# A change to a kernel

A Trainium2 kernel in raw Bass. Each change is traced through the code before it is run; then its result is given, and at the end why.

## The inputs

From the reference program:

~~~python
kernel_name = 'mk_adaln_ffn_d1_seqx_r8_d5fad7'
~~~

The reference program's inputs, by name, type and shape:

~~~text
x: float32 [16, 128, 128]
cond_64: float32 [16, 64]
mask_BxS_bf1: bool [16, 128]
L0_cond_g_norm: float32 [128]
L0_cond_Wq: float32 [128, 1024]
L0_cond_Wkv: float32 [128, 128]
L0_cond_q_scale: float32 [64]
L0_cond_k_scale: float32 [64]
L0_cond_null_attn_bias: float32 [16]
L0_cond_w0: float32 [1, 128]
L0_cond_b0: float32 [128]
L0_cond_g0: float32 [128]
L0_cond_w1: float32 [128, 128]
L0_cond_b1: float32 [128]
L0_cond_g1: float32 [128]
L0_cond_w2: float32 [128, 16]
L0_cond_b2: float32 [16]
L0_cond_Wout: float32 [1024, 128]
L0_cond_g_out: float32 [128]
L0_ffn_sg: float32 [352, 128]
L0_ffn_su: float32 [352, 128]
L0_ffn_sd: float32 [128, 352]
L0_ffn_rg: float32 [7, 352, 128]
L0_ffn_ru: float32 [7, 352, 128]
L0_ffn_rd: float32 [7, 128, 352]
L0_ffn_wr: float32 [7, 128]
L0_ffn_rb: float32 [7]
~~~

## The kernel

This version passes the check below. Parts that the changes do not touch are left out, as marked.

~~~python
from contextlib import ExitStack
import concourse.bass as bass
from concourse import mybir
ALU = mybir.AluOpType
ACT = mybir.ActivationFunctionType
AX_X = mybir.AxisListType.X
F32 = mybir.dt.float32
F32R = mybir.dt.float32r
I32 = mybir.dt.int32
U32 = mybir.dt.uint32
P = 128
NEG = -1e30
EPS = 1e-5
NORM_GUARD_SQ = 1e-24
RSQRT_MAGIC = float(0x5F3759DF)
def need(eng, sem, value):
    if not isinstance(value, int) or value > 0:
        eng.wait_ge(sem, value)
def adaln_ffn_kernel(nc: bass.Bass, x, cond, mask, g_norm, wq, wkv, q_scale, k_scale, null_bias, w0, b0, g0,
                     w1, b1, g1, w2, b2, wout, g_out, shared_gate, shared_up, shared_down, routed_gate, routed_up, routed_down, router_w, router_bias, out):
    NB, S, D = x.shape
    H = null_bias.shape[0]
    DH = cond.shape[1]
    HD = H * DH
    NE, I, _ = routed_gate.shape
    assert S == P and D == P and 2 * DH == P
    SCALE = 8.0
    KEYS = S + 1
    VW = DH + 1
    HC = 4
    NCH = H // HC
    QT = HD // P
    HALF = QT // 2
# ... lines 34 to 44 stand in the diff
    SHARE_AT, DEST_AT, ROW = D, D + 1, D + 2
    NOWHERE = 1 << 20
    RING = 4
    LAPS = (TILES - NB - RING) // RING
    ctx = ExitStack()
    with ctx:
        def sb(name, shape, dt=F32):
            return ctx.enter_context(nc.sbuf_tensor(name, shape, dt))
        def sem(name):
            return ctx.enter_context(nc.semaphore(name))
        def shared(tile, at, *shape, parts=P):
            n = 1
            for k in shape:
                n *= k
            dims = " ".join(f"d{k}" for k in range(len(shape)))
            return tile[0:parts, at:at + n].rearrange(f"p ({dims}) -> p {dims}", **{f"d{k}": v for k, v in enumerate(shape)})
        bank = [ctx.enter_context(nc.psum_tensor(f"bank{i}", [P, 512], F32)) for i in range(8)]
        bias_dram = nc.dram_tensor("bias_rows", (H, P, 2 * P), F32, kind="Internal").ap()
        sent_dram = nc.dram_tensor("sent_rows", (ROUTED * P, ROW), F32, kind="Internal").ap()
        result_dram = nc.dram_tensor("result_rows", (TOP * NB * S, D), F32, kind="Internal").ap()
        ident = sb("ident", [P, P])
        xs = sb("xs", [P, NB, D])
        xn = sb("xn", [P, NB, D])
        xnT = sb("xnT", [P, NB * S])
        wq_sb = sb("wq_sb", [P, HD])
        wkv_sb = sb("wkv_sb", [P, 2 * DH])
        wo_sb = sb("wo_sb", [P, QT, D])
        gcol = sb("gcol", [P, 1])
        kq = sb("kq", [P, 3, DH])
        stat = sb("stat", [P, 8, 32])
        kraw = sb("kraw", [P, NB + 1, DH])
        KB = sb("KB", [P, NB, 2, KEYS])
        V1 = sb("V1", [P, NB, VW])
        NV = sb("NV", [NULL_ROWS, H, VW], F32R)
        bias = sb("bias", [P, H, KEYS])
        biasm_space = sb("biasm_space", [P, 2 * H * KEYS])
        BIASM_FREE = 2 * ICH * IC + 2 * ICH * P
        biasm = shared(biasm_space, 0, 2, H, KEYS)
        kdup = shared(biasm_space, 0, NB + 1, 2, DH)
        madd = sb("madd", [P, NB, KEYS])
        b2r = sb("b2r", [P, H])
        nullb = sb("nullb", [P, H])
        w2_sb = sb("w2_sb", [P, H])
# ... lines 88 to 91 left out
        hrev = sb("hrev", [P, H])
        hrevT = sb("hrevT", [H, 2 * P])
        q_space = sb("q_space", [P, 2 * QT * P])
        qT = shared(q_space, 0, 2, QT * P)
        mlp_w = shared(q_space, 0, 1, P)
        mlp_r = shared(q_space, P, 5, P)
        hA = shared(q_space, 6 * P, P)
        hB = shared(q_space, 7 * P, P)
        sq = sb("sq", [P, QT * P])
        mask_u8 = sq[:, 0:NB * S // 4].bitcast(mask.dtype).rearrange("p (b s) -> p b s", b=NB)
        hsel = sb("hsel", [P, QT, H])
        rn = sb("rn", [P, 2, H])
        norm_in = sb("norm_in", [P, 2, 32])
        p_space = sb("p_space", [P, 2 * H * KEYS])
        Pb = shared(p_space, 0, 2, H, KEYS)
        squares = shared(p_space, 0, NB, D)
        ksq = shared(p_space, H * KEYS, NB + 1, DH)
        null_v = shared(p_space, 0, H, VW, parts=NULL_ROWS)
        mx = sb("mx", [P, 2, H])
        pT = sb("pT", [P, 2, HC * P])
        pnT = sb("pnT", [NULL_ROWS, P], F32R)
        pn3 = sb("pn3", [P, NULL_ROWS // H, H], F32R)
        inv_den = sb("inv_den", [P, HC])
        o_space = sb("o_space", [P, 2 * HD])
        o_sb = shared(o_space, 0, 2, HD)
        draw = shared(o_space, 0, 2, ICH * IC)
        oT_space = sb("oT_space", [P, 2 * QT * P])
        oT = shared(oT_space, 0, 2, QT * P)
        graw = shared(oT_space, 0, 2, 2, ICH, D, parts=IC)
        y_sb = xn
        send = (shared(p_space, 0, NB, ROW), shared(biasm_space, BIASM_FREE, NB, ROW))
        GH = sb("GH", [P, E, 2, I], F32R)
        GL = sb("GL", [P, E, 2, I], F32R)
        DT = sb("DT", [IC, E, ICH, D])
# ... lines 126 to 128 left out
        act_sb = shared(sq, 0, 2, I)
        h_sb = shared(biasm_space, 0, 2, ICH * IC)
        hT = shared(biasm_space, 2 * ICH * IC, 2, ICH * P, parts=IC)
        router_sb = sb("router_sb", [NE, D])
# ... lines 133 to 156 left out
        before = shared(q_space, 2 * P, P)
# ... lines 158 to 171 left out
        bias_stored, bias_loaded, out_stored = sem("bias_stored"), sem("bias_loaded"), sem("out_stored")
        const_made, pool_step, dve_step, act_step, pe_step = (sem(n) for n in (
            "const_made", "pool_step", "dve_step", "act_step", "pe_step"))
        mask_made, null_made, null_split, pn_high, pn_split = (sem(n) for n in (
            "mask_made", "null_made", "null_split", "pn_high", "pn_split"))
        expert_turned, expert_high, expert_low, expert_down = (sem(n) for n in (
# ... lines 178 to 195 left out
        (mlp_normed, mlp_active, mlp_turned, mlp_kept, mlp_made, hrev_made, w_scaled, x_centred, x_squared, x_normed,
         x_turned, xT_kept, kv_made, k_kept, k_squared, k_normed, k_turned, kT_kept, y_centred, y_squared,
         y_turned, yT_kept, router_turned, router_kept, logits_made, gap_made, gap_exped) = (sem(n) for n in (
             "mlp_normed mlp_active mlp_turned mlp_kept mlp_made hrev_made w_scaled x_centred x_squared x_normed "
             "x_turned xT_kept kv_made k_kept k_squared k_normed k_turned kT_kept y_centred y_squared "
             "y_turned yT_kept router_turned router_kept logits_made gap_made gap_exped").split())
        block = ctx.enter_context(nc.Block())
        def spread(ap, n):
            return ap.unsqueeze(2).to_broadcast([ap.shape[0], ap.shape[1], n])
        def row(v, n=P):
            return bass.AP(v.tensor, v.offset, [[0, n], [1, v.shape[-1]]])
        def run_steps(eng, step):
            for t in range(PEEL):
                step(t, t % 2, lambda k, t=t: 0 <= t - k < NB)
            with eng.Fori(0, (NB - PEEL) // 2) as i:
# ... lines 211 to 214 left out
        def run_tiles(eng, step):
# ... lines 216 to 220 left out
            with eng.Fori(0, NB // RING - 1) as i:
# ... lines 222 to 225 left out
            with eng.Fori(0, LAPS) as i:
# ... lines 227 to 230 left out
        def load_expert(sp, e, p):
            full = (ICH - 1) * IC
            if isinstance(e, int) and e == 0:
                ups, down = (shared_gate, shared_up), shared_down
            else:
                ups = tuple(w[bass.ds(e - 1, 1), :, :].rearrange("a i d -> (a i) d") for w in (routed_gate, routed_up))
                down = routed_down[bass.ds(e - 1, 1), :, :].rearrange("a h i -> (a h) i")
            for k, src in enumerate(ups):
                sp.dma_start(graw[:, p, k, 0:ICH - 1, :],
# ... lines 240 to 266 stand in the diff
            def load_rows(r, m):
                sp.dma_start(rows_in[:, m, :], sent_dram[bass.ds(r * P, P), :]).then_inc(rows_loaded[m], 16)
            sp.wait_ge(rows_sent, 16 * TOP * NB)
            for r in range(RING):
                load_rows(r, r)
            with sp.Fori(0, (ROUTED - RING) // RING) as i:
                for m in range(RING):
                    sp.wait_ge(dest_kept, RING * i + (m + 1))
                    load_rows(RING * i + (RING + m), m)
            for r in range(ROUTED - ROUTED % RING, ROUTED):
                sp.wait_ge(dest_kept, r - RING + 1)
                load_rows(r, r % RING)
            for m in range(RING):
                sp.wait_ge(result_sent[m], 16 * (ROUTED // RING + (m < ROUTED % RING)))
            for g in range(NB // 4):
                for k in range(TOP):
                    sp.dma_start(result_in[k][:, 4 * g:4 * g + 4, :],
                                 result_dram[(k * NB + 4 * g) * P:(k * NB + 4 * g + 4) * P, :].rearrange(
                                     "(b p) d -> p b d", p=P)).then_inc(result_loaded[g], 16)
            for g in range(NB // 4):
                sp.wait_ge(fin_made, g + 1)
                sp.dma_start(out[4 * g:4 * g + 4, :, :].rearrange("b s d -> s b d"),
                             xs[:, 4 * g:4 * g + 4, :]).then_inc(out_stored, 16)
            sp.wait_ge(out_stored, 16 * (NB // 4))
        @block.gpsimd
        def _(pool):
            done = 0
            def own(ins):
                nonlocal done
                done += 1
                ins.then_inc(pool_step, 1)
                pool.wait_ge(pool_step, done)
            own(nc.gpsimd.memset(ident[:, :], 0.0))
            nc.gpsimd.affine_select(out=ident[:, :], in_=ident[:, :], compare_op=ALU.not_equal, fill=1.0, base=0,
                                    pattern=[[-1, P]], channel_multiplier=1).then_inc(const_made, 1)
            own(nc.gpsimd.memset(hsel[:, :, :], 1.0))
            own(nc.gpsimd.affine_select(out=hsel[:, :, :], in_=hsel[:, :, :], compare_op=ALU.is_ge, fill=0.0, base=0,
                                        pattern=[[2 * DH, QT], [-DH, H]], channel_multiplier=1))
            nc.gpsimd.affine_select(out=hsel[:, :, :], in_=hsel[:, :, :], compare_op=ALU.is_ge, fill=0.0, base=DH - 1,
                                    pattern=[[-2 * DH, QT], [DH, H]], channel_multiplier=-1).then_inc(const_made, 1)
            nc.gpsimd.iota(pos[:, :], pattern=[[0, 1]], base=P - 1, channel_multiplier=-1,
                           allow_small_or_imprecise_dtypes=True).then_inc(const_made, 1)
            nc.gpsimd.iota(iota7[:, :], pattern=[[1, NE]], base=0, channel_multiplier=0,
                           allow_small_or_imprecise_dtypes=True).then_inc(const_made, 1)
            nc.gpsimd.memset(V1[:, :, DH:VW], 1.0).then_inc(const_made, 1)
            nc.gpsimd.memset(draw[:, :, I:ICH * IC], 0.0).then_inc(const_made, 1)
            nc.gpsimd.memset(KB[:, :, :, :], 0.0).then_inc(const_made, 1)
            nc.gpsimd.memset(hrevT[:, P:2 * P], NEG).then_inc(const_made, 1)
            nc.gpsimd.memset(fill_row[:, 0:DEST_AT], 0.0).then_inc(const_made, 1)
            nc.gpsimd.memset(madd[:, :, S:KEYS], 0.0).then_inc(const_made, 1)
            nc.gpsimd.memset(null_v[:, :, DH:VW], 1.0).then_inc(const_made, 1)
            nc.gpsimd.memset(NV[:, :, :].bitcast(F32), 0.0).then_inc(const_made, 1)
            nc.gpsimd.memset(pn3[:, :, :].bitcast(F32), 0.0).then_inc(const_made, 1)
            nc.gpsimd.memset(fill_row[:, DEST_AT:ROW].bitcast(I32), NOWHERE).then_inc(const_made, 1)
            nc.gpsimd.iota(iota_tile[:, :], pattern=[[1, ROUTED]], base=0, channel_multiplier=0,
                           allow_small_or_imprecise_dtypes=True).then_inc(const_made, 1)
            nc.gpsimd.iota(dest[:, :, :], pattern=[[NB * S, TOP], [S, NB]], base=0, channel_multiplier=1).then_inc(const_made, 1)
# ... lines 324 to 329 stand in the diff
                rows = slice(at, at + H)
                nc.gpsimd.affine_select(out=null_v[rows, :, :], in_=null_v[rows, :, :], compare_op=ALU.is_equal, fill=0.0,
                                        base=0, pattern=[[-1, H], [0, VW]], channel_multiplier=1).then_inc(null_made, 1)
            pool.wait_ge(mask_made, 2)
            pool.wait_ge(k_turned, NB // 4 + 1)
            pool.wait_ge(bias_loaded, 16)
            pool.wait_ge(dma_mlp, 16 * MLP_DMAS)
            def step(t, p, on):
                for c in range(NCH):
                    heads = slice(c * HC, (c + 1) * HC)
                    if on(1):
                        pool.wait_ge(maxed, NCH * (t - 1) + c + 1)
                        v = Pb[:, 1 - p, heads, :]
                        nc.gpsimd.tensor_tensor(v, v, spread(mx[:, 1 - p, heads], KEYS),
                                                ALU.subtract).then_inc(shifted, 1)
                    if on(0):
                        nc.gpsimd.tensor_tensor(biasm[:, p, heads, :], bias[:, heads, :],
                                                madd[:, bass.ds(t, 1), :].to_broadcast([P, HC, KEYS]),
                                                ALU.add).then_inc(biasm_made, 1)
# ... lines 349 to 358 left out
            for k, made in ((0, send0_made), (1, send1_made)):
                pool.wait_ge(made, 3)
                for b in range(NB):
                    nc.gpsimd.indirect_dma_start(
                        out=sent_dram[:, :], out_offset=bass.IndirectOffsetOnAxis(ap=row_index[:, k, b:b + 1], axis=0),
                        in_=send[k][:, b, :], in_offset=None).then_inc(rows_sent, 16)
            def send_result(r, m):
                pool.wait_ge(down_kept, r + (NB + 1))
                nc.gpsimd.indirect_dma_start(
                    out=result_dram[:, :], out_offset=bass.IndirectOffsetOnAxis(ap=dest_ring[:, m:m + 1], axis=0),
                    in_=result[:, m, :], in_offset=None, bounds_check=TOP * NB * S - 1,
# ... lines 370 to 372 left out
        def keep_expert(act, e):
            for k in range(2):
                act.wait_ge(expert_turned, 3 * e + k + 1)
                nc.scalar.activation(GH[:, bass.ds(e, 1), k, :].rearrange("p a i -> p (a i)"), bank[4 + k][:, 0:I],
                                     ACT.Copy).then_inc(expert_high, 1)
            act.wait_ge(expert_turned, 3 * e + 3)
            nc.scalar.activation(DT[:, bass.ds(e, 1), :, :].rearrange("p a c d -> p (a c d)"),
                                 bank[6][0:IC, 0:ICH * P], ACT.Copy).then_inc(expert_down, 1)
        @block.scalar
        def _(act):
            act.dma_start(mask_u8[:, :, :], bass.AP(mask.tensor, 0, [[0, P], [S, NB], [1, S]])).then_inc(dma_mask, 16)
            for k, v in enumerate((b0, g0, b1, g1)):
                act.dma_start(mlp_r[:, k, :], row(v)).then_inc(dma_mlp, 16)
            act.dma_start(mlp_r[:, 4, :], row(w0[0, :])).then_inc(dma_mlp, 16)
            act.dma_start(mlp_w[:, 0, :], w1).then_inc(dma_mlp, 16)
            act.dma_start(w2_sb[:, :], w2).then_inc(dma_mlp, 16)
            act.dma_start(b2r[:, :], row(b2)).then_inc(dma_mlp, 16)
            act.dma_start(nullb[:, :], row(null_bias)).then_inc(dma_mlp, 16)
# ... lines 391 to 414 stand in the diff
                    if on(0):
                        half = slice(c * HALF * P, (c + 1) * HALF * P)
                        act.wait_ge(q_made, 2 * t + c + 1)
                        need(act, scored, NCH * (t - 1))
                        nc.scalar.activation(qT[:, p, half], bank[4][:, :], ACT.Copy).then_inc(q_kept, 1)
                        act.wait_ge(q_kept, 2 * t + c + 1)
                        need(act, sumsq_made, t)
                        nc.scalar.activation(sq[:, half], qT[:, p, half], ACT.Square).then_inc(q_squared, 1)
                def exp(c, back=1):
# ... lines 424 to 427 left out
                def keep_pn():
                    if on(2):
                        act.wait_ge(pn_turned, t - 1)
                        need(act, mixed, NCH * (t - 2))
                        nc.scalar.activation(pnT[:, :], bank[7][0:NULL_ROWS, 0:P], ACT.Copy).then_inc(pn_kept, 1)
                def keep_pT(c):
                    if on(2):
                        n = NCH * (t - 2) + c
                        act.wait_ge(p_turned, n + 1)
                        need(act, mixed, n - 1)
                        nc.scalar.activation(pT[:, c % 2, :], bank[5][:, :], ACT.Copy).then_inc(p_kept, 1)
                def keep_oT(c):
                    if on(3):
                        act.wait_ge(o_turned, 2 * (t - 3) + c + 1)
                        need(act, y_made, t - 3)
# ... lines 443 to 459 left out
            nc.scalar.activation(squares[:, :, :], y_sb[:, :, :], ACT.Square).then_inc(y_squared, 1)
# ... lines 461 to 464 left out
            nc.scalar.activation(send[1][:, :, 0:D], send[0][:, :, 0:D], ACT.Copy).then_inc(send1_made, 1)
            act.wait_ge(gap_made, 1)
            nc.scalar.activation(share[:, 1, :], share[:, 3, :], ACT.Exp).then_inc(gap_exped, 1)
            def step(u, m, lap, kind):
                if kind(3):
                    n = u - 3
                    act.wait_ge(h_turned, n + 1)
                    need(act, down_made, n - 1)
                    nc.scalar.activation(hT[:, (m - 3) % 2, :], bank[4 + (m - 3) % 2][0:IC, 0:ICH * P],
                                         ACT.Copy).then_inc(hT_kept, 1)
                if kind(0):
                    need(act, up_made, u - 1)
                    if kind(0) == "shared":
                        src = YT[:, bass.ds(u * P, P)]
# ... lines 479 to 482 left out
                if kind(1):
                    n = u - 1
                    act.wait_ge(gate_made, n + 1)
                    need(act, h_made, n - 1)
                    nc.scalar.activation(act_sb[:, (m - 1) % 2, :], bank[2 * ((m - 1) % 2)][:, 0:I], ACT.Silu).then_inc(silu_made, 1)
            run_tiles(act, step)
        @block.vector
        def _(dve):
            done = 0
            def own(ins):
                nonlocal done
                done += 1
                ins.then_inc(dve_step, 1)
                dve.wait_ge(dve_step, done)
            def rsqrt(y, v, tmp, own):
                own(nc.vector.tensor_scalar(tmp.bitcast(I32), v.bitcast(I32), 1, None, ALU.logical_shift_right))
                own(nc.vector.tensor_scalar(y.bitcast(I32), tmp.bitcast(I32), -1.0, RSQRT_MAGIC, ALU.mult, ALU.add))
                for k in range(3):
                    own(nc.vector.tensor_tensor(tmp, y, y, ALU.mult))
                    own(nc.vector.scalar_tensor_tensor(tmp, tmp, -0.5, v, ALU.mult, ALU.mult))
                    last = nc.vector.scalar_tensor_tensor(y, tmp, 1.5, y, ALU.add, ALU.mult)
# ... lines 504 to 509 stand in the diff
                own(nc.vector.bn_stats(bst[:, :], hA[:, :]))
                own(nc.vector.bn_aggr(bmv[:, :], bst[:, :]))
                own(nc.vector.tensor_scalar(brs[:, 0:1], bmv[:, 1:2], EPS, None, ALU.add))
# ... lines 513 to 562 stand in the diff
            own(nc.vector.tensor_scalar(vk, vk, NORM_GUARD_SQ, None, ALU.max))
            own(rsqrt(rk, vk, tk, own))
            own(nc.vector.tensor_tensor(kraw[:, :, :], kraw[:, :, :], spread(rk, DH), ALU.mult))
            for k in range(2):
# ... lines 567 to 572 stand in the diff
                    rows = slice(k * DH, (k + 1) * DH)
                    last = nc.vector.tensor_copy(KB[rows, 4 * g:4 * g + 4, k, 0:S],
                                                 bank[g % 4][rows, :].rearrange("p (b n) -> p b n", b=4))
                last.then_inc(kT_kept, 1)
            dve.wait_ge(k_turned, NB // 4 + 1)
            for k in range(2):
# ... lines 579 to 596 stand in the diff
                    if on(1):
                        n = NCH * (t - 1) + c
                        dve.wait_ge(scored, n + 1)
                        dve.wait_ge(biasm_made, n + 1)
                        if c == 0:
                            dve.wait_ge(rnorm_made, t)
                            need(dve, p_turned, NCH * (t - 2))
                            need(dve, pn_split, t - 2)
                            need(dve, shifted, NCH * (t - 2))
                        for k in range(HC):
                            h = c * HC + k
                            src = bank[2 * (c % 2) + k // 2][:, (k % 2) * KEYS:(k % 2 + 1) * KEYS]
                            last = nc.vector.scalar_tensor_tensor(Pb[:, q, h, :], src, rn[:, q, h:h + 1],
                                                                  biasm[:, q, h, :], ALU.mult, ALU.add)
                        last.then_inc(biased, 1)
                        dve.wait_ge(biased, n + 1)
                        nc.vector.tensor_reduce(mx[:, q, c * HC:(c + 1) * HC], Pb[:, q, c * HC:(c + 1) * HC, :],
                                                AX_X, ALU.max).then_inc(maxed, 1)
                def split_pn():
                    if on(2):
                        dve.wait_ge(exped, NCH * (t - 1))
                        need(dve, pn_turned, t - 2)
                        nc.vector.tensor_copy(pn3[:, 0, :], Pb[:, p, :, S]).then_inc(pn_high, 1)
                        dve.wait_ge(pn_high, t - 1)
                        nc.vector.tensor_copy(pn3[:, 2, :], pn3[:, 0, :].bitcast(F32))
                        nc.vector.tensor_tensor(pn3[:, 4, :], Pb[:, p, :, S], pn3[:, 0, :].bitcast(F32),
                                                ALU.subtract).then_inc(pn_split, 1)
                def keep_o(c):
                    if on(2):
                        n = NCH * (t - 2) + c
                        dve.wait_ge(mixed, n + 1)
                        av = bank[6][:, 0:HC * VW].rearrange("p (h d) -> p h d", h=HC)
                        need(dve, o_kept, n)
                        nc.vector.reciprocal(inv_den[:, :], av[:, :, DH]).then_inc(den_made, 1)
                        dve.wait_ge(den_made, n + 1)
                        if c == 0:
                            need(dve, o_turned, 2 * (t - 3))
                        nc.vector.tensor_tensor(o_sb[:, p, c * HC * DH:(c + 1) * HC * DH].rearrange("p (h d) -> p h d", h=HC),
                                                av[:, :, 0:DH], spread(inv_den[:, :], DH), ALU.mult).then_inc(o_kept, 1)
                def keep_y():
                    if on(4):
                        dve.wait_ge(y_made, t - 3)
                        nc.vector.tensor_copy(y_sb[:, bass.ds(t - 4, 1), :].rearrange("p a d -> p (a d)"),
                                              bank[7][:, 0:D]).then_inc(y_kept, 1)
                def norms():
                    if on(0):
# ... lines 643 to 650 left out
                        rsqrt(rn[:, p, :], norm_in[:, 0, 0:H], norm_in[:, 1, 0:H], link).then_inc(rnorm_made, 1)
# ... lines 652 to 667 left out
            nc.vector.tensor_tensor(y_sb[:, :, :], y_sb[:, :, :], spread(ma, D), ALU.subtract).then_inc(y_centred, 1)
# ... lines 669 to 673 left out
            nc.vector.tensor_tensor(send[0][:, :, 0:D], send[0][:, :, 0:D], gor[:, :].unsqueeze(1).to_broadcast([P, NB, D]),
                                    ALU.mult).then_inc(send0_made, 1)
# ... lines 676 to 691 left out
            nc.vector.tensor_tensor(load[:, :, :], chosen[:, 0, :, :], chosen[:, 1, :, :], ALU.add).then_inc(load_made, 1)
            nc.vector.tensor_tensor(share[:, 3, :], best[:, 1, :], best[:, 0, :], ALU.subtract).then_inc(gap_made, 1)
# ... lines 694 to 728 left out
            nc.vector.tensor_tensor(send[1][:, :, SHARE_AT], share[:, 2, :], share[:, 1, :], ALU.mult).then_inc(send1_made, 1)
            own(nc.vector.tensor_tensor(passed[:, :, :], spread(iota_tile[:, :], NE - 1),
                                        ends[:, 0:NE - 1].unsqueeze(1).to_broadcast([P, ROUTED, NE - 1]), ALU.is_ge))
            own(nc.vector.tensor_reduce(tile_float[:, :], passed[:, :, :], AX_X, ALU.add))
            nc.vector.tensor_scalar(tile_expert[:, RING:RING + ROUTED], tile_float[:, :], 1.0, None, ALU.add).then_inc(table_made, 1)
            own(nc.vector.memset(h_sb[:, :, I:ICH * IC], 0.0))
            def step(u, m, lap, kind):
                if kind(0):
# ... lines 737 to 740 left out
                    else:
                        src = YT[:, bass.ds(u * P, P)]
                    dve.wait_ge(yh_made, u + 1)
                    nc.vector.tensor_tensor(yl[:, m % 2, :], src, yh[:, m % 2, :].bitcast(F32), ALU.subtract).then_inc(yl_made, 1)
                    if kind(0) == "routed":
                        nc.vector.tensor_copy(share_of[:, bass.ds(r, 1)], rows_in[:, m, SHARE_AT:DEST_AT])
                        nc.vector.tensor_copy(dest_of[:, bass.ds(r, 1)], rows_in[:, m, DEST_AT:ROW].bitcast(U32)).then_inc(dest_kept, 1)
                if kind(1):
# ... lines 749 to 751 left out
                    need(dve, h_turned, n - 1)
                    up = bank[2 * q + 1][:, 0:I]
                    if kind(1) == "shared":
                        ins = nc.vector.tensor_tensor(h_sb[:, q, 0:I], act_sb[:, q, :], up, ALU.mult)
                    else:
                        dve.wait_ge(dest_kept, n - NB + 1)
                        ins = nc.vector.scalar_tensor_tensor(h_sb[:, q, 0:I], act_sb[:, q, :], share_of[:, bass.ds(n - NB, 1)],
                                                             up, ALU.mult, ALU.mult)
                    ins.then_inc(h_made, 1)
                if kind(3):
                    n, q = u - 3, (m - 3) % RING
                    dve.wait_ge(down_made, n + 1)
                    if kind(3) == "shared":
                        xb = xs[:, bass.ds(n, 1), :].rearrange("p a d -> p (a d)")
                        nc.vector.tensor_tensor(xb, bank[7][:, 0:D], xb, ALU.add).then_inc(down_kept, 1)
                    else:
                        lap_n = lap - (1 if m < 3 else 0)
                        need(dve, result_sent[q], 16 * (lap_n - NB // RING))
                        nc.vector.tensor_copy(result[:, q, :], bank[7][:, 0:D])
                        nc.vector.tensor_copy(dest_ring[:, q:q + 1], dest_of[:, bass.ds(n - NB, 1)]).then_inc(down_kept, 1)
            run_tiles(dve, step)
            dve.wait_ge(down_kept, TILES)
            for g in range(NB // 4):
                dve.wait_ge(result_loaded[g], 16 * TOP)
                xg = xs[:, 4 * g:4 * g + 4, :]
                own(nc.vector.tensor_tensor(xg, xg, result_in[0][:, 4 * g:4 * g + 4, :], ALU.add))
                nc.vector.tensor_tensor(xg, xg, result_in[1][:, 4 * g:4 * g + 4, :], ALU.add).then_inc(fin_made, 1)
        @block.tensor
        def _(pe):
            def turn(out, in_):
                n = in_.shape[0]
# ... lines 783 to 797 stand in the diff
                if b % 4 == 3:
                    last.then_inc(x_turned, 1)
            pe.wait_ge(w_scaled, 2)
            for b in range(NB):
                if b % 4 == 0:
                    pe.wait_ge(xT_kept, b // 4 + 1)
# ... lines 804 to 809 stand in the diff
                    pe.wait_ge(kT_kept, 1)
# ... lines 811 to 838 stand in the diff
                q = 1 - p
                if isinstance(t, int) and t > NB:
                    pe.wait_ge(y_kept, t - 4)
                def scores(c):
                    if on(1):
                        n = NCH * (t - 1) + c
                        pe.wait_ge(q_kept, 2 * t)
                        need(pe, biased, n - 1)
                        for k in range(2):
                            tile = 2 * c + k
                            last = mm(bank[2 * (c % 2) + k][:, 0:2 * KEYS], qT[:, q, tile * P:(tile + 1) * P],
                                      KB[:, bass.ds(t - 1, 1), :, :].rearrange("p a k n -> p (a k n)"), True, True)
                        last.then_inc(scored, 1)
                def queries(c):
                    if on(0):
                        if c == 0:
                            need(pe, oT_kept, 2 * (t - 3))
                        else:
                            pe.wait_ge(q_kept, 2 * t + 1)
                        for k in range(HALF):
                            tile = c * HALF + k
                            last = mm(bank[4][:, k * P:(k + 1) * P], wq_sb[:, tile * P:(tile + 1) * P],
                                      xnT[:, bass.ds(t * P, P)], True, True)
                        last.then_inc(q_made, 1)
                def turn_pn():
                    if on(2):
                        pe.wait_ge(pn_split, t - 1)
                        need(pe, rnorm_made, min(t, NB) if isinstance(t, int) else t)
                        turn(bank[7][0:NULL_ROWS, 0:P], pn3[:, :, :].rearrange("p a h -> p (a h)").bitcast(F32)).then_inc(pn_turned, 1)
                def turn_p(c):
                    if on(2):
                        n = NCH * (t - 2) + c
                        pe.wait_ge(exped, n + 1)
                        need(pe, p_kept, n)
                        for k in range(HC):
                            last = turn(bank[5][:, k * P:(k + 1) * P], Pb[:, p, c * HC + k, 0:S])
                        last.then_inc(p_turned, 1)
                def mix(c):
                    if on(2):
# ... lines 878 to 880 left out
                        need(pe, o_kept, n)
                        mm(bank[6][:, 0:HC * VW], pnT[:, :],
                           NV[:, c * HC:(c + 1) * HC, :].rearrange("p h d -> p (h d)"), True, False)
                        for k in range(HC):
                            last = mm(bank[6][:, k * VW:(k + 1) * VW], pT[:, c % 2, k * P:(k + 1) * P],
                                      V1[:, bass.ds(t - 2, 1), :].rearrange("p a d -> p (a d)"), False, k == HC - 1)
# ... lines 887 to 934 left out
            turn(bank[4][:, 0:NE], router_sb[:, :]).then_inc(router_turned, 1)
# ... lines 936 to 953 left out
            def step(u, m, lap, kind):
# ... lines 955 to 958 left out
                if kind(0) == "routed":
# ... lines 960 to 962 left out
                    turn(bank[6][:, 0:P], rows_in[:, m, 0:D]).then_inc(tile_turned, 1)
# ... lines 964 to 1015 left out
~~~

## The check

Each version is built for the chip and then run in the instruction-level simulator with its race detector on. The run must end, and the outputs must be finite and agree with the reference within bounds. A version can fail by a data race, a semaphore race, a deadlock, NaN or inf, wrong values, a read of memory that it has not written, or a refusal by the build. The simulator fills memory that was never written with NaN and refuses most reads of bytes that still belong to an earlier tile.

## Change 1, to the kernel above

~~~diff
--- before.py
+++ after.py
@@ -34,11 +34,12 @@
     STAGES = 4
     PEEL = 4
     CHAIN = 11
-    SMALL_DMAS, MLP_DMAS, EXPERT_DMAS = 4, 13, 5
+    SMALL_DMAS, MLP_DMAS, EXPERT_DMAS = 4, 12, 5
     NULL_ROWS = 5 * H
     ICH = 3
     IC = -(-I // ICH)
     E = NE + 1
+    BIAS_AFTER = 6
     TOP = 2
     ROUTED = (TOP * NB * S + NE * (P - 1)) // P
     TILES = NB + ROUTED
@@ -240,27 +241,27 @@
                              src[0:full, :].rearrange("(c p) d -> p c d", p=IC)).then_inc(dma_expert[p], 16)
                 sp.dma_start(graw[0:I - full, p, k, ICH - 1, :], src[full:I, :]).then_inc(dma_expert[p], 16)
             sp.dma_start(draw[:, p, 0:I], down).then_inc(dma_expert[p], 16)
+        def spread_bias(sp):
+            sp.wait_ge(hrev_made, 1)
+            sp.dma_start(bias_dram, hrevT[:, :].unsqueeze(1).to_broadcast([H, P, 2 * P])).then_inc(bias_stored, 16)
+            sp.wait_ge(bias_stored, 16)
+            sp.dma_start(bias[:, :, 0:S], bass.AP(bias_dram.tensor, P - 1, [[2 * P - 1, P], [2 * P * P, H], [1, S]])).then_inc(bias_loaded, 16)
         @block.sync
         def _(sp):
             sp.dma_start(xs[:, :, :], x.rearrange("b s d -> s b d")).then_inc(dma_x, 16)
+            sp.dma_start(wkv_sb[:, :], wkv).then_inc(dma_wq, 16)
             sp.dma_start(wq_sb[:, :], wq).then_inc(dma_wq, 16)
-            sp.dma_start(wkv_sb[:, :], wkv).then_inc(dma_wq, 16)
             sp.dma_start(gcol[:, :], g_norm.rearrange("(p a) -> p a", a=1)).then_inc(dma_wq, 16)
             sp.dma_start(kq[:, 0, :], row(q_scale)).then_inc(dma_small, 16)
             sp.dma_start(kq[:, 1, :], row(k_scale)).then_inc(dma_small, 16)
             sp.dma_start(kraw[:, NB, :], row(cond[0, :])).then_inc(dma_small, 16)
             sp.dma_start(null_v[:, :, 0:DH], bass.AP(cond.tensor, cond[1, :].offset,
                                                      [[0, NULL_ROWS], [0, H], [1, DH]])).then_inc(dma_small, 16)
-            for w in range(2):
-                load_expert(sp, w, w)
-            with sp.Fori(0, (E - 2) // 2) as j:
-                for p in range(2):
-                    sp.wait_ge(expert_turned, 3 * (2 * j + p) + 3)
-                    load_expert(sp, 2 * j + (2 + p), p)
-            sp.wait_ge(hrev_made, 1)
-            sp.dma_start(bias_dram, hrevT[:, :].unsqueeze(1).to_broadcast([H, P, 2 * P])).then_inc(bias_stored, 16)
-            sp.wait_ge(bias_stored, 16)
-            sp.dma_start(bias[:, :, 0:S], bass.AP(bias_dram.tensor, P - 1, [[2 * P - 1, P], [2 * P * P, H], [1, S]])).then_inc(bias_loaded, 16)
+            for e in range(E):
+                need(sp, expert_turned, 3 * (e - 1))
+                load_expert(sp, e, e % 2)
+                if e == BIAS_AFTER - 1:
+                    spread_bias(sp)
             sp.wait_ge(const_made, 19)
             sp.dma_start(sent_dram.rearrange("(t p) c -> p t c", p=P),
                          fill_row[:, :].unsqueeze(1).to_broadcast([P, ROUTED, ROW])).then_inc(rows_filled, 16)
@@ -324,6 +325,10 @@
             nc.gpsimd.memset(row_index[:, :, :], 0).then_inc(const_made, 1)
             nc.gpsimd.memset(dest_ring[:, :], 0).then_inc(const_made, 1)
             nc.gpsimd.memset(tile_expert[:, :], 1).then_inc(const_made, 1)
+            pool.wait_ge(dma_wq, 48)
+            nc.gpsimd.tensor_scalar(wkv_sb[:, :], wkv_sb[:, :], gcol[:, 0:1], None, ALU.mult).then_inc(w_scaled, 1)
+            nc.gpsimd.tensor_scalar(wq_sb[:, :], wq_sb[:, :], gcol[:, 0:1], None, ALU.mult).then_inc(w_scaled, 1)
+            pool.wait_ge(w_scaled, 2)
             pool.wait_ge(dma_small, 16 * SMALL_DMAS)
             pool.wait_ge(const_made, 19)
             for at in (0, 2 * H, 4 * H):
@@ -391,24 +396,23 @@
             act.dma_start(gor[:, :], row(g_out)).then_inc(dma_mlp, 16)
             act.dma_start(rbr[:, :], row(router_bias)).then_inc(dma_mlp, 16)
             act.dma_start(router_sb[:, :], router_w).then_inc(dma_mlp, 16)
-            act.dma_start(wo_sb[:, :, :], wout.rearrange("(t p) n -> p t n", p=P)).then_inc(dma_mlp, 16)
+            act.dma_start(wo_sb[:, :, :], wout.rearrange("(t p) n -> p t n", p=P)).then_inc(dma_wo, 16)
+            act.wait_ge(x_centred, 1)
+            nc.scalar.activation(squares[:, :, :], xn[:, :, :], ACT.Square).then_inc(x_squared, 1)
             act.wait_ge(mlp_normed, 1)
             nc.scalar.activation(hA[:, :], hA[:, :], ACT.Silu).then_inc(mlp_active, 1)
-            act.wait_ge(mlp_normed, 2)
-            nc.scalar.activation(hA[:, :], hA[:, :], ACT.Silu).then_inc(mlp_active, 1)
-            act.wait_ge(x_centred, 1)
-            nc.scalar.activation(squares[:, :, :], xn[:, :, :], ACT.Square).then_inc(x_squared, 1)
             for g in range(NB // 4):
                 act.wait_ge(x_turned, g + 1)
                 nc.scalar.activation(xnT[:, g * 512:(g + 1) * 512], bank[g % 4][:, :], ACT.Copy).then_inc(xT_kept, 1)
+            act.wait_ge(mlp_normed, 2)
+            nc.scalar.activation(hA[:, :], hA[:, :], ACT.Silu).then_inc(mlp_active, 1)
+            keep_expert(act, 0)
+            keep_expert(act, 1)
             act.wait_ge(k_kept, 4)
             act.wait_ge(dma_small, 16 * SMALL_DMAS)
             nc.scalar.activation(ksq[:, :, :], kraw[:, :, :], ACT.Square).then_inc(k_squared, 1)
-            for e in range(2):
+            for e in range(2, E):
                 keep_expert(act, e)
-            with act.Fori(0, (E - 2) // 2) as j:
-                for p in range(2):
-                    keep_expert(act, 2 * j + (2 + p))
             def step(t, p, on):
                 q = 1 - p
                 def keep_q(c):
@@ -504,6 +508,13 @@
                     if k < 2:
                         own(last)
                 return last
+            def low_expert(e):
+                for k in range(2):
+                    dve.wait_ge(expert_high, 2 * e + k + 1)
+                    nc.vector.tensor_tensor(GL[:, bass.ds(e, 1), k, :].rearrange("p a i -> p (a i)"),
+                                            bank[4 + k][:, 0:I],
+                                            GH[:, bass.ds(e, 1), k, :].rearrange("p a i -> p (a i)").bitcast(F32),
+                                            ALU.subtract).then_inc(expert_low, 1)
             dve.wait_ge(dma_mask, 16)
             nc.vector.tensor_scalar(madd[:, :, 0:S], mask_u8[:, :, :], 1.0, -NEG, ALU.subtract, ALU.mult).then_inc(mask_made, 1)
             def layer_norm_small(g):
@@ -513,50 +524,42 @@
                 own(rsqrt(brs[:, 1:2], brs[:, 0:1], brs[:, 2:3], own))
                 own(nc.vector.tensor_scalar(hA[:, :], hA[:, :], bmv[:, 0:1], brs[:, 1:2], ALU.subtract, ALU.mult))
                 nc.vector.tensor_tensor(hA[:, :], hA[:, :], mlp_r[:, g, :], ALU.mult).then_inc(mlp_normed, 1)
+            dve.wait_ge(dma_small, 16 * SMALL_DMAS)
+            own(nc.vector.tensor_tensor(kq[:, 2, :], kq[:, 0, :], kq[:, 1, :], ALU.mult))
+            ma, va, ta, ra = (stat[:, k, 0:NB] for k in range(4))
+            dve.wait_ge(dma_x, 16)
+            own(nc.vector.tensor_reduce(ma, xs[:, :, :], AX_X, ALU.add))
+            own(nc.vector.tensor_scalar(ma, ma, 1.0 / D, None, ALU.mult))
+            nc.vector.tensor_tensor(xn[:, :, :], xs[:, :, :], spread(ma, D), ALU.subtract).then_inc(x_centred, 1)
             dve.wait_ge(dma_mlp, 16 * MLP_DMAS)
             nc.vector.tensor_copy(bias[:, :, S], nullb[:, :]).then_inc(mask_made, 1)
             dve.wait_ge(dma_mlp, 16 * MLP_DMAS)
             dve.wait_ge(const_made, 19)
             own(nc.vector.scalar_tensor_tensor(hA[:, :], mlp_r[:, 4, :], pos[:, 0:1], mlp_r[:, 0, :], ALU.mult, ALU.add))
             layer_norm_small(1)
+            dve.wait_ge(x_squared, 1)
+            own(nc.vector.tensor_reduce(va, squares[:, :, :], AX_X, ALU.add))
+            own(nc.vector.tensor_scalar(va, va, 1.0 / D, EPS, ALU.mult, ALU.add))
+            own(rsqrt(ra, va, ta, own))
+            nc.vector.tensor_tensor(xn[:, :, :], xn[:, :, :], spread(ra, D), ALU.mult).then_inc(x_normed, 1)
             dve.wait_ge(mlp_turned, 1)
             nc.vector.tensor_copy(hB[:, :], bank[7][:, 0:P]).then_inc(mlp_kept, 1)
             dve.wait_ge(mlp_made, 1)
             own(nc.vector.tensor_tensor(hA[:, :], bank[7][:, 0:P], mlp_r[:, 2, :], ALU.add))
             layer_norm_small(3)
+            for g in range(NB // 4):
+                dve.wait_ge(kv_made, g + 1)
+                kv = bank[g % 4][:, :].rearrange("p (b n) -> p b n", b=4)
+                nc.vector.tensor_copy(kraw[:, 4 * g:4 * g + 4, :], kv[:, :, 0:DH])
+                nc.vector.tensor_copy(V1[:, 4 * g:4 * g + 4, 0:DH], kv[:, :, DH:2 * DH]).then_inc(k_kept, 1)
+            low_expert(0)
+            low_expert(1)
             dve.wait_ge(mlp_turned, 2)
             nc.vector.tensor_copy(hB[:, :], bank[7][:, 0:P]).then_inc(mlp_kept, 1)
             dve.wait_ge(mlp_made, 2)
             nc.vector.tensor_tensor(hrev[:, :], bank[7][:, 0:H], b2r[:, :], ALU.add).then_inc(mlp_kept, 1)
             dve.wait_ge(mlp_turned, 3)
             nc.vector.tensor_copy(hrevT[:, 0:P], bank[7][0:H, 0:P]).then_inc(hrev_made, 1)
-            dve.wait_ge(dma_wq, 48)
-            nc.vector.tensor_scalar(wq_sb[:, :], wq_sb[:, :], gcol[:, 0:1], None, ALU.mult).then_inc(w_scaled, 1)
-            nc.vector.tensor_scalar(wkv_sb[:, :], wkv_sb[:, :], gcol[:, 0:1], None, ALU.mult).then_inc(w_scaled, 1)
-            dve.wait_ge(dma_small, 16 * SMALL_DMAS)
-            dve.wait_ge(null_made, 3)
-            for at in (0, 2 * H, 4 * H):
-                rows = slice(at, at + H)
-                nc.vector.tensor_copy(NV[rows, :, :], null_v[rows, :, :]).then_inc(null_split, 1)
-            rows = slice(2 * H, 3 * H)
-            dve.wait_ge(null_split, 3)
-            nc.vector.tensor_tensor(NV[rows, :, :], null_v[rows, :, :], NV[rows, :, :].bitcast(F32), ALU.subtract).then_inc(null_split, 1)
-            own(nc.vector.tensor_tensor(kq[:, 2, :], kq[:, 0, :], kq[:, 1, :], ALU.mult))
-            ma, va, ta, ra = (stat[:, k, 0:NB] for k in range(4))
-            dve.wait_ge(dma_x, 16)
-            own(nc.vector.tensor_reduce(ma, xs[:, :, :], AX_X, ALU.add))
-            own(nc.vector.tensor_scalar(ma, ma, 1.0 / D, None, ALU.mult))
-            nc.vector.tensor_tensor(xn[:, :, :], xs[:, :, :], spread(ma, D), ALU.subtract).then_inc(x_centred, 1)
-            dve.wait_ge(x_squared, 1)
-            own(nc.vector.tensor_reduce(va, squares[:, :, :], AX_X, ALU.add))
-            own(nc.vector.tensor_scalar(va, va, 1.0 / D, EPS, ALU.mult, ALU.add))
-            own(rsqrt(ra, va, ta, own))
-            nc.vector.tensor_tensor(xn[:, :, :], xn[:, :, :], spread(ra, D), ALU.mult).then_inc(x_normed, 1)
-            for g in range(NB // 4):
-                dve.wait_ge(kv_made, g + 1)
-                kv = bank[g % 4][:, :].rearrange("p (b n) -> p b n", b=4)
-                nc.vector.tensor_copy(kraw[:, 4 * g:4 * g + 4, :], kv[:, :, 0:DH])
-                nc.vector.tensor_copy(V1[:, 4 * g:4 * g + 4, 0:DH], kv[:, :, DH:2 * DH]).then_inc(k_kept, 1)
             dve.wait_ge(k_squared, 1)
             vk, tk, rk = (stat[:, 4 + k, 0:NB + 1] for k in range(3))
             own(nc.vector.tensor_reduce(vk, ksq[:, :, :], AX_X, ALU.add))
@@ -567,6 +570,14 @@
                 last = nc.vector.scalar_tensor_tensor(kdup[:, :, k, :], kraw[:, :, :], SCALE,
                                                       kq[:, 2:3, :].to_broadcast([P, NB + 1, DH]), ALU.mult, ALU.mult)
             last.then_inc(k_normed, 1)
+            dve.wait_ge(dma_small, 16 * SMALL_DMAS)
+            dve.wait_ge(null_made, 3)
+            for at in (0, 2 * H, 4 * H):
+                rows = slice(at, at + H)
+                nc.vector.tensor_copy(NV[rows, :, :], null_v[rows, :, :]).then_inc(null_split, 1)
+            rows = slice(2 * H, 3 * H)
+            dve.wait_ge(null_split, 3)
+            nc.vector.tensor_tensor(NV[rows, :, :], null_v[rows, :, :], NV[rows, :, :].bitcast(F32), ALU.subtract).then_inc(null_split, 1)
             for g in range(NB // 4):
                 dve.wait_ge(k_turned, g + 1)
                 for k in range(2):
@@ -579,18 +590,8 @@
                 rows = slice(k * DH, (k + 1) * DH)
                 last = nc.vector.tensor_copy(KB[rows, :, k, S], bank[0][rows, 0:1].to_broadcast([DH, NB]))
             last.then_inc(kT_kept, 1)
-            def low_expert(e):
-                for k in range(2):
-                    dve.wait_ge(expert_high, 2 * e + k + 1)
-                    nc.vector.tensor_tensor(GL[:, bass.ds(e, 1), k, :].rearrange("p a i -> p (a i)"),
-                                            bank[4 + k][:, 0:I],
-                                            GH[:, bass.ds(e, 1), k, :].rearrange("p a i -> p (a i)").bitcast(F32),
-                                            ALU.subtract).then_inc(expert_low, 1)
-            for e in range(2):
+            for e in range(2, E):
                 low_expert(e)
-            with dve.Fori(0, (E - 2) // 2) as j:
-                for p in range(2):
-                    low_expert(2 * j + (2 + p))
             def step(t, p, on):
                 q = 1 - p
                 def scores(c):
@@ -783,15 +784,29 @@
                 return nc.tensor.transpose(out, in_, ident[0:n, 0:n])
             def mm(out, a, b, start, stop):
                 return nc.tensor.matmul(out, a, b, start=start, stop=stop, skip_group_check=True)
-            pe.wait_ge(const_made, 19)
-            pe.wait_ge(dma_mlp, 16 * MLP_DMAS)
-            for k, w in enumerate((mlp_w[:, 0, :], w2_sb[:, :])):
+            def bias_layer(k, w):
                 pe.wait_ge(mlp_active, k + 1)
                 turn(bank[7][:, 0:P], hA[:, :]).then_inc(mlp_turned, 1)
                 pe.wait_ge(mlp_kept, k + 1)
                 mm(bank[7][:, 0:w.shape[1]], hB[:, :], w, True, True).then_inc(mlp_made, 1)
-            pe.wait_ge(mlp_kept, 3)
-            turn(bank[7][0:H, 0:P], hrev[:, :]).then_inc(mlp_turned, 1)
+            pe.wait_ge(const_made, 19)
+            pe.wait_ge(dma_mlp, 16 * MLP_DMAS)
+            def expert(n):
+                p, first = n % 2, n == 0
+                pe.wait_ge(dma_expert[p], 16 * EXPERT_DMAS * (n // 2 + 1))
+                for k in range(2):
+                    if not first:
+                        pe.wait_ge(expert_low, 2 * (n - 1) + k + 1)
+                    for c in range(ICH):
+                        w = min(IC, I - c * IC)
+                        last = turn(bank[4 + k][:, c * IC:c * IC + w], graw[0:w, p, k, c, :])
+                    last.then_inc(expert_turned, 1)
+                if not first:
+                    pe.wait_ge(expert_down, n)
+                for c in range(ICH):
+                    last = turn(bank[6][0:IC, c * P:(c + 1) * P], draw[:, p, c * IC:(c + 1) * IC])
+                last.then_inc(expert_turned, 1)
+            bias_layer(0, mlp_w[:, 0, :])
             pe.wait_ge(x_normed, 1)
             for b in range(NB):
                 last = turn(bank[b // 4][:, (b % 4) * P:(b % 4 + 1) * P], xn[:, b, :])
@@ -804,6 +819,11 @@
                 last = mm(bank[b // 4][:, (b % 4) * P:(b % 4 + 1) * P], xnT[:, b * P:(b + 1) * P], wkv_sb[:, :], True, True)
                 if b % 4 == 3:
                     last.then_inc(kv_made, 1)
+            expert(0)
+            expert(1)
+            bias_layer(1, w2_sb[:, :])
+            pe.wait_ge(mlp_kept, 3)
+            turn(bank[7][0:H, 0:P], hrev[:, :]).then_inc(mlp_turned, 1)
             pe.wait_ge(k_normed, 1)
             for b in range(NB + 1):
                 if b == NB:
@@ -811,28 +831,11 @@
                 last = turn(bank[b // 4 % 4][:, (b % 4) * P:(b % 4 + 1) * P], kdup[:, b, :, :].rearrange("p a d -> p (a d)"))
                 if b % 4 == 3 or b == NB:
                     last.then_inc(k_turned, 1)
-            def expert(n, p, first):
-                for k in range(2):
-                    if not first:
-                        pe.wait_ge(expert_low, 2 * (n - 1) + k + 1)
-                    for c in range(ICH):
-                        w = min(IC, I - c * IC)
-                        last = turn(bank[4 + k][:, c * IC:c * IC + w], graw[0:w, p, k, c, :])
-                    last.then_inc(expert_turned, 1)
-                if not first:
-                    pe.wait_ge(expert_down, n)
-                for c in range(ICH):
-                    last = turn(bank[6][0:IC, c * P:(c + 1) * P], draw[:, p, c * IC:(c + 1) * IC])
-                last.then_inc(expert_turned, 1)
-            for e in range(2):
-                pe.wait_ge(dma_expert[e], 16 * EXPERT_DMAS)
-                expert(e, e, e == 0)
-            with pe.Fori(0, (E - 2) // 2) as j:
-                for p in range(2):
-                    pe.wait_ge(dma_expert[p], 16 * EXPERT_DMAS * (j + 2))
-                    expert(2 * j + (2 + p), p, False)
+            for n in range(2, E):
+                expert(n)
             pe.wait_ge(kT_kept, NB // 4 + 1)
             pe.wait_ge(null_split, 4)
+            pe.wait_ge(dma_wo, 16)
             pe.wait_ge(expert_down, E)
             pe.wait_ge(expert_low, 2 * E)
             def step(t, p, on):
~~~

### Trace

1. Hunks in order.
 - Constants: MLP_DMAS goes from 13 to 12; BIAS_AFTER = 6 is new.
 - SP: wkv is loaded before wq; the expert loads are unrolled; `spread_bias` runs after e == 5.
 - Pool: the `wkv_sb` and `wq_sb` scaling (w_scaled) arrives, ahead of the null_v selects.
 - ACT: `wo_sb` now counts on dma_wo; the Square into `squares` (p_space) moves ahead of the Silus; experts 0 and 1 are kept earlier.
 - DVE: `low_expert` is defined earlier; the kq product, the mean and x_centred move to the front; variance and x_normed go between the MLP norms; the kraw/V1 copies and low_expert(0), (1) come earlier; the NV split (null_split) moves behind k_normed; the remaining experts are unrolled.
 - PE: `bias_layer` and `expert(n)` are helpers; experts 0 and 1 follow the kv matmuls; there is a new wait on dma_wo.

2. Sizes. ACT waits `k_kept, 4` for NB // 4 groups, so NB = 16. P = D = 128, DH = 64, KEYS = 129, VW = 65. `ksq` starts at H*129 and has 17*64 = 1088 floats, which must fit in 2*H*129, so H is at least 9. With HC = 4 and 32-aligned null rows at 2H, H = 16 fits: NULL_ROWS = 80 and QT = 8.

3. Does 12 match the MLP loads? b0, g0, b1, g1 make 4; w0, w1, w2, b2 and null_bias make 9; g_out, router_bias and router_w make 12. It matches with wo removed. `wo_sb` is awaited by `pe.wait_ge(dma_wo, 16)` before the attention steps. The declaration of dma_wo would be in the unprinted semaphore lines (158 to 171), which the diff does not touch; it cannot be confirmed. That leaves a small chance of a missing name.

4. Are the unrolled loads safe? For e = 0 and 1, `3 * (e - 1)` is -3 and 0, so `need` waits for nothing. e = 2 waits for 3 (expert 0 turned), e = 5 for 12 (expert 3), and the last, taking E = 8, waits for 18 (expert 5). Slot e % 2 is then free. PE waits for 80 * (n // 2 + 1): 80 for n = 0 and 1, 160 for n = 2, 320 for n = 7. Each expert issues 2*2 + 1 = 5 DMAs, and two experts of one slot never overlap in flight, because the later load follows the earlier expert's turning. This closes.

5. Is the Pool scaling legal and ordered? `pool.wait_ge(dma_wq, 48)` covers all three loads, the operands are in SBUF, and gcol is a [P, 1] scalar. PE waits for w_scaled 2 before the kv matmuls; the query matmuls come later on PE. The order of the wkv and wq loads is irrelevant, as 48 needs all of them. This closes.

6. Could the moved waits form a cycle? PE runs bias_layer(0), the x turns, kv, experts 0 and 1, then bias_layer(1). bias_layer(0) needs mlp_active 1, which ACT gives after x_squared; x_squared needs x_centred, which DVE gives first. x_normed needs x_squared, then DVE waits for mlp_turned 1 from PE; no cycle. The second Silu needs mlp_normed 2, which DVE reaches before its kv copies. expert(1) waits for expert_low 1 and 2, which DVE gives after k_kept 4 and ACT's keep_expert(0). `spread_bias` needs hrev_made, which DVE gives before its k_squared wait. expert(3) needs expert_low 6, from low_expert(2) after KB; the k turns precede it on PE, and `kT_kept, 1` is given at g = 0. NV needs null_made 3, which Pool reaches after dma_wq and dma_small alone. No deadlock appears.

7. PSUM banks: the experts use 4, 5 and 6, x/kv/k use 0 to 3, the MLP uses 7. The kv copies of all four groups precede k_normed, which gates the k turns on banks 0 to 3. No new conflict is seen.

8. The moved Square writes `squares = shared(p_space, 0, NB, D)`: floats 0 to 2047 of p_space on 128 partitions. What else occupies those bytes? `null_v = shared(p_space, 0, H, VW, parts=NULL_ROWS)` starts at the same offset: with H = 16, floats 0 to 1039 on partitions 0 to 79. The two share storage for any H. So the lifetime of null_v must end before the Square starts.

9. Who touches null_v? SP's DMA fills columns 0:DH (dma_small). Pool does `memset(null_v[:, :, DH:VW], 1.0)` and, after `pool.wait_ge(const_made, 19)`, three `affine_select` calls in place with null_made. DVE reads it in the NV split after `dve.wait_ge(null_made, 3)`.

 In the old order that split stood on DVE ahead of the mean and x_centred, and ACT's Square waits for x_centred. Thus the wait for null_made, plus DVE issuing the split first, kept the Square behind every null_v use.

10. What orders them now? DVE waits only for dma_small 64, then dma_x 16, and gives x_centred. ACT does `act.wait_ge(x_centred, 1)` and writes `squares`. The DMA into null_v is covered by dma_small. Pool is not: there is no wait on const_made 19 or null_made between DVE's start and x_centred, nor on ACT before the Square. Pool in turn waits for dma_wq, w_scaled, dma_small and const_made, none of which follows x_squared. So `affine_select` on null_v (a read and a write) and the Square (a write) hit the same bytes from two engines with nothing between them. The Trainium skill's overview says engines run in parallel and meet only through semaphores. This is a race on any timing.

11. DVE's `tensor_reduce(va, squares...)` waits for x_squared only, so Pool's selects race with that read too. It does wait for const_made 19 earlier in its stream, which covers the memset for that read but not the selects.

12. Even were Pool's accesses early, the split now stands after k_normed. By then `squares` has overwritten null_v, so NV would take squared activations instead of the null values; x_squared precedes k_normed through x_normed and kv_made. Values would be wrong on every such schedule. If Pool selects after the Square, its fill of 0 corrupts the variance, or it selects among squares. Either way nothing restores null_v.

13. The remaining places: ksq begins at H*KEYS = 2064, beyond 2047 for H = 16, so it does not meet squares. kdup sits in biasm_space, and h_sb there is written later. mask_u8 in sq is read before the queries. hA stays ordered by mlp_turned, mlp_kept and mlp_made.

14. Weighing: the overlap of `squares` and null_v is certain from printed lines. Its first sign is an unordered pair, Pool's memset or selects against ACT's Square, which the race detector sees before the outputs are compared. Wrong values stand behind it, and an undeclared dma_wo is a lesser, unseen possibility. The forecast is a data race on p_space.

Verdict before the run: it fails with a data race (chance of passing: 3 in 100).

### Result

The version failed with a data race.

~~~text
RaceCondition: Single-core race (core 0)
WRITE(p_space) without proper synchronization with prior op WRITE(p_space) which is Pool instruction #19, but this WRITE is only synchronized with Pool instructions through #4.
Prior Instruction I-217 :  PL Memset out=[dt.float32@p_space_set+64:[[4128, 80], [65, 16]]] mode=Const constant=1065353216  update:S[const_made]++1
Current Instruction I-633 : ACT Activation wait:S[x_centred]>=1 out=[dt.float32@p_space_set:[[4128, 128], [1, 2048]]] in=[dt.float32@xn_set:[[2048, 128], [1, 2048]], 0, 1, 0] func=ActivationFunctionType.Square  update:S[x_squared]++1
~~~

## Trying a fix

Steps 8, 10 and 12 found it: I-217, Pool's memset into `null_v`, meets I-633, ACT's Square into `squares`, with `p_space` shared. Waiting on Pool alone would leave the late NV split reading squares; moving `null_v` behind `kdup` separates both lifetimes and keeps the new order.

~~~diff
--- before.py
+++ after.py
@@ -108,5 +108,5 @@
         squares = shared(p_space, 0, NB, D)
         ksq = shared(p_space, H * KEYS, NB + 1, DH)
-        null_v = shared(p_space, 0, H, VW, parts=NULL_ROWS)
+        null_v = shared(biasm_space, (NB + 1) * 2 * DH, H, VW, parts=NULL_ROWS)
         mx = sb("mx", [P, 2, H])
         pT = sb("pT", [P, 2, HC * P])
~~~

With H = 16, `kdup` ends at float 2176 and `null_v` at 3216, inside the 4128 of `biasm_space`. Pool's later `biasm` writes follow `k_turned` 5, whose last turn needs `kT_kept` 1, which DVE gives after the NV split. No printed early tile meets the new place. The risks are a left-out tile there and a second fault among the reordered streams that the first one hid; both look small. Chance of passing: 85 in 100.

The patched version passed the check.

The run confirms that, with `null_v` moved, the check reports no fault in the reordered streams; the patched version was not run on a chip. The patch cures the fault: the shared bytes are gone, and no wait was added or dropped. No overlap between engines and no part of the change is given up. Another place was the `squares` of x, laid over `kdup`, which DVE writes after it has reduced them.

## Why change 1 failed

The deciding rule comes from the message and the Trainium skill's overview: engines run in parallel, ordered only by semaphores. In the passing kernel `dve.wait_ge(null_made, 3)` and the NV split stood ahead of `x_centred`, so ACT's wait for it covered every use of null_v.

A chip would be harmed (not run): the Square precedes `k_normed` through x_squared, x_normed and kv_made, so NV would be built from squares whatever the timing.

The trace in hindsight. The forecast was right, by the real cause. Steps 8 to 10 decided it. One word is false: step 10 says that DVE waits "only" for dma_small and dma_x, but `dve.wait_ge(dma_mask, 16)` stands earlier in its stream; that wait follows no Pool access to null_v, so the conclusion holds. Recounted: H = 16 agrees with the message's row of 4128 = 2*16*129; also 12 MLP loads, and 18 as the last load's wait with E = 8.

Step 3 left the declaration of dma_wo open, in unprinted lines; the failing run, which got past the build, and the patched version settle it. E = 8 in step 4 was taken without its ground; it follows from E = NE + 1 and the printed shape of `L0_ffn_rg`, [7, 352, 128]. Step 12's second fault, squares read as null values, is absent from the patched version, since null_v no longer lies in `p_space`. Its effect was not run.

To carry over. When a reordering moves a reader of a view such as `null_v` past a write to another view of the same space, check which wait used to keep that write behind the view's last use, and whether it moved away with the reader.
